# Graph layer: edge messages, degree-scaled aggregation, node MLP, residual, normalisation

A Trainium2 kernel in raw Bass, and a series of changes to it. Each change is traced through the code, then its result is given.

The edge stage walks batches of four tiles. Pool gathers source rows into the `xs` ring, PE and `dve` form and sum messages, `act` scales each sum into `scaled`, and Pool scatters it to `agg_scratch` in HBM. The final tile is summed across partitions on PE and added with an accumulating scatter. The node stage then walks `STEPS` steps of four row groups: `sp` loads `xn` and `ag`, PE runs the two node matrix products, `act`, `dve` and Pool normalise, and `sp` stores `on`. Ordering between engines is by explicit semaphores; `run` unrolls the first rounds and the tail and loops the rest with `Count` values.

## The inputs

The reference program's inputs, by name, type and shape:

~~~text
x: float32 [100000, 128]
src: int32 [50000]
dst: int32 [50000]
edge_attr_64: float32 [50000, 64]
L0_gnn_W1n: float32 [128, 128]
L0_gnn_b1n: float32 [128]
L0_gnn_W2n: float32 [128, 128]
L0_gnn_b2n: float32 [128]
L0_gnn_W1e: float32 [64, 128]
L0_gnn_b1e: float32 [128]
L0_gnn_W2e: float32 [128, 128]
L0_gnn_b2e: float32 [128]
L0_gnn_gin_eps: float32 []
L0_gnn_rms_w: float32 [128]
~~~

## The kernel

This version passes the check below. Parts that the changes do not touch are left out, as marked.

~~~python
import concourse.bass as bass
from concourse import mybir
from contextlib import ExitStack
class Count:
    def __init__(self, i, per, base, first=1):
        self.i, self.per, self.base, self.first = i, per, base, first
    def __add__(self, k):
        return Count(self.i, self.per, self.base + k, self.first)
    def __sub__(self, k):
        return Count(self.i, self.per, self.base - k, self.first)
    def __mul__(self, k):
        return Count(self.i, self.per * k, self.base * k, self.first)
    def __floordiv__(self, k):
        assert self.per % k == 0
        return Count(self.i, self.per // k, self.base // k, self.first)
    def value(self):
        return self.i * self.per + self.base if self.base >= 0 else self.i * self.per - -self.base
def build(nc, x, src, dst, edge_attr, W1n, b1n, W2n, b2n, W1e, b1e, W2e, b2e, gin_eps, rms_w, out):
    f32 = mybir.dt.float32
    bf16 = mybir.dt.bfloat16
    f16 = mybir.dt.float16
    i32 = mybir.dt.int32
    ALU = mybir.AluOpType
    ACT = mybir.ActivationFunctionType
    P = 128
    N, D = x.shape
    E, ED = edge_attr.shape
    RMS_EPS = 1.1920929e-07
    EPS_FLOOR = 1e-12
    LN_EPS = 1e-05
    TB = 4
    W = TB * P
    T = -(-E // P)
    BATCHES = -(-T // TB)
    BATCHES += BATCHES % 2
    CW = BATCHES * TB
    LAST_P = E - (P - 1) * T
    FIN_B, FIN_J = (T - 1) // TB, (T - 1) % TB
    assert 0 < LAST_P < T and FIN_B == BATCHES - 1 and FIN_J < TB - 1
    NO_NODE = 2 * N
    XS = 40
    HQ = 4
    SR = 4
    EB = 4
    DR = 4
    TEMPS = 8
    DRAIN = 7
    XN_FREE = 20
    ROWS = (P - 1) // 16 * 16
    SKIP = 1000000.0
    BIG = 65536.0
    HIGH = -(-N // P)
    HIGH += HIGH % 2
    HCH = -(-HIGH // P)
    DIGIT = 2048
    assert E < 65504 and (N + P) * 2 < 2 ** 24
    NPP = N // P
    NREM = N - NPP * P
    BN = 16
    SPB = BN // TB
    BLOCKS = -(-(NPP + 1) // BN)
    LASTC = NPP - (BLOCKS - 1) * BN
    assert 0 < LASTC < BN
    STEPS = SPB * BLOCKS
    XR, AR = 4, 4
    RR, ZR = 4, 16
    OUT_LAG = 6
    OR = 4
    SPLIT = BLOCKS - 4
    agg_d = nc.dram_tensor("agg_scratch", (N + P, D), f32)
    agg_rows = agg_d[:, :]
    with ExitStack() as ctx:
        def sb(name, shape, dt=f32):
            return ctx.enter_context(nc.sbuf_tensor(name, shape, dt))
        def sem(name):
            return ctx.enter_context(nc.semaphore(name))
        def sems(name, n):
            return [sem(f"{name}{i}") for i in range(n)]
        ident = sb("ident", [P, P])
        iota_i = sb("iota_i", [P, HIGH], i32)
# ... lines 81 to 102 left out
        def sb(name, shape, dt=f32):
            return early.enter_context(nc.sbuf_tensor(name, shape, dt))
# ... lines 105 to 142 left out
        def sb(name, shape, dt=f32):
            return counting.enter_context(nc.sbuf_tensor(name, shape, dt))
# ... lines 145 to 152 left out
        def sb(name, shape, dt=f32):
            return summing.enter_context(nc.sbuf_tensor(name, shape, dt))
# ... lines 155 to 160 left out
        def sb(name, shape, dt=f32):
            return early.enter_context(nc.sbuf_tensor(name, shape, dt))
# ... lines 163 to 166 left out
        sums = sb("sums", [P, 2, TB, D])
        scaled = sb("scaled", [P, SR, TB, D])
        early.close()
        def sb(name, shape, dt=f32):
            return persistent.enter_context(nc.sbuf_tensor(name, shape, dt))
        res = sb("res", [P, RR, TB, D])
        on = sb("on", [P, OR, BN, D])
        xn = sb("xn", [P, XR, BN, D])
        cT = sb("cT", [P, 2, W])
        hn = sb("hn", [P, 2, W])
        xsc = sb("xsc", [P, 2, TB, D])
        ag = sb("ag", [P, AR, BN, D])
        z = sb("z", [P, ZR, TB, D])
        squares = sb("squares", [P, 4, TB, D])
        ssq = sb("ssq", [P, 4, BN])
        rms = sb("rms", [P, 4, TB])
        stats = sb("stats", [P, 2, BN, 6])
        mean2 = sb("mean2", [P, 2, BN])
        apart2 = sb("apart2", [P, 2, BN])
        within = sb("within", [P, 2, BN])
        between = sb("between", [P, 2, BN])
        total = sb("total", [P, 2, BN])
        variance = sb("variance", [P, 2, BN])
        spread = sb("spread", [P, 2, BN])
        neg_mean = sb("neg_mean", [P, 4, BN])
        offset = sb("offset", [P, 4, BN])
        rstd = sb("rstd", [P, 4, BN])
        ps = [ctx.enter_context(nc.psum_tensor(f"bank{i}", [P, 512], f32)) for i in range(8)]
        src_padded = sem("src_padded")
# ... lines 196 to 223 left out
        ends_turned = sem("ends_turned")
        lengths_ready = sem("lengths_ready")
        dd_ready = sem("dd_ready")
        dd_scaled = sem("dd_scaled")
        lists_ready = sem("lists_ready")
        ea_in = sems("ea_in", 2)
        xs_in = sems("xs_in", XS)
        highq_ready = sem("highq_ready")
        picks_ready = sem("picks_ready")
        first_counted = sem("first_counted")
        second_counted = sem("second_counted")
        first_picked = sem("first_picked")
        deg_picked = sem("deg_picked")
# ... lines 237 to 242 left out
        h_ready = sem("h_ready")
        m_done = sem("m_done")
        msg_ready = sem("msg_ready")
        weighed = sem("weighed")
        summed = sem("summed")
        scaled_ready = sem("scaled_ready")
        scattered = sems("scattered", SR)
        fin_summed = sem("fin_summed")
        fin_scaled = sem("fin_scaled")
        fin_added = sem("fin_added")
        xn_in = sems("xn_in", XR)
        ag_in = sems("ag_in", AR)
        ag_first = sems("ag_first", SPB)
        out_sent = sems("out_sent", OR)
        cT_done = sem("cT_done")
        cT_ready = sem("cT_ready")
        hn_done = sem("hn_done")
        hn_ready = sem("hn_ready")
        o_done = sem("o_done")
        w_set = sem("w_set")
# ... lines 263 to 273 left out
        mean_ready = sem("mean_ready")
        spread_ready = sem("spread_ready")
        rstd_ready = sem("rstd_ready")
        fin_ready = sem("fin_ready")
        fin_last = sem("fin_last")
        offset_ready = sem("offset_ready")
        fin_dve = sem("fin_dve")
        sp_passed = sem("sp_passed")
        pool_passed = sem("pool_passed")
        pe_passed = sem("pe_passed")
        block = ctx.enter_context(nc.Block())
        def at(n):
            return n.value() if isinstance(n, Count) else n
        def need(eng, s, value):
            if isinstance(value, Count):
                assert value.per * value.first + value.base > 0
            if not (isinstance(value, int) and value <= 0):
                eng.wait_ge(s, at(value))
        def apart(eng, passed):
            eng.sem_inc(passed, 1)
        def run(eng, total, unroll, step, tail=0, head=1, peel=0, begin=0):
            rounds = total // unroll - peel
            for n in range(begin, head * unroll):
                step(n, n % unroll)
            with eng.Fori(head, rounds) as i:
                for u in range(unroll):
                    step(Count(i, unroll, u, head), u)
            for n in range(rounds * unroll, total + tail):
                step(n, n % unroll)
        def live(n, total):
            return not isinstance(n, int) or 0 <= n < total
        def block_loads(B, ring):
            return (B // ring + 1 + (isinstance(B, int) and B == BLOCKS - 1)) * 16
        def ag_landed(B, slot):
            return block_loads(B, AR) - 16 * (slot == 0)
        def place(n, u):
            return n // SPB, (u // SPB) % XR, (u // SPB) % AR, (u % SPB) * TB
        ZERO_FIRST = 8
        ZERO_AHEAD = len(agg_zeroed)
        ZERO_DMAS = BLOCKS + 2
        EA_TAIL = BATCHES - LAST_P // (EB * TB) * EB
        WEIGHTS = 8
        def ea_rows(b):
            return max(0, min(EB * TB, LAST_P - b * EB * TB))
        def ea_dmas(b):
            return 1 if ea_rows(b) == EB * TB else 3 if ea_rows(b) else 2
        def ea_loaded(b):
            if isinstance(b, Count):
                return (b // (2 * EB) + 1) * 16
            return 16 * sum(ea_dmas(k) for k in range(b // EB % 2, b // EB + 1, 2))
        def plain(b):
            return min(TB, T - 1 - b * TB)
        x_main = x[0:NPP * P, :].rearrange("(p i) d -> p i d", p=P)
        ag_main = agg_d[0:NPP * P, :].rearrange("(p i) d -> p i d", p=P)
        out_main = out[0:NPP * P, :].rearrange("(p i) d -> p i d", p=P)
        @block.sync
        def _(sp):
# ... lines 331 to 337 left out
            def zero(first, last):
                for k in range(first, min(last, BLOCKS)):
                    c, w = k * BN, min(BN, NPP - k * BN)
                    need(sp, agg_zeroed[k % ZERO_AHEAD], 16 * (k // ZERO_AHEAD))
                    sp.dma_start(ag_main[:, c:c + w, :], zeros[:, 0:w, :]).then_inc(agg_zeroed[k % ZERO_AHEAD], 16)
# ... lines 343 to 357 left out
                def rows(lo, hi, n):
                    sp.dma_start(ea[lo:hi, s, 0:n, :].rearrange("p t d -> p (t d)"),
                                 bass.AP(edge_attr.tensor, (lo * T + first) * ED, [[T * ED, hi - lo], [1, n * ED]])
                                 ).then_inc(ea_in[s], 16)
# ... lines 362 to 371 left out
            zero(ZERO_FIRST, BLOCKS)
            sp.dma_start(agg_d[NPP * P:N, :], zeros[0:NREM, 0, :]).then_inc(agg_zeroed[BLOCKS % ZERO_AHEAD], 16)
            sp.dma_start(agg_d[N:N + P, :], zeros[:, 0, :]).then_inc(agg_zeroed[(BLOCKS + 1) % ZERO_AHEAD], 16)
            for b in range(2, -(-BATCHES // EB)):
                edge_loads(b)
            def load_block(tile, slot, whole, view, B, landed):
                if isinstance(B, int) and B == BLOCKS - 1:
                    sp.dma_start(tile[:, slot, 0:LASTC, :], view[:, B * BN:NPP, :]).then_inc(landed, 16)
                    sp.dma_start(tile[0:NREM, slot, LASTC, :], whole[NPP * P:N, :]).then_inc(landed, 16)
                else:
                    sp.dma_start(tile[:, slot, :, :], view[:, bass.ds(at(B * BN), BN), :]).then_inc(landed, 16)
            sp.wait_ge(msg_ready, BATCHES - XN_FREE)
            for B in range(XR):
                load_block(xn, B, x, x_main, B, xn_in[B])
            sp.wait_ge(fin_added, 16)
            for h in range(SPB):
                sp.dma_start(ag[:, 0, h * TB:(h + 1) * TB, :], ag_main[:, h * TB:(h + 1) * TB, :]).then_inc(ag_first[h], 16)
            def node_block(B, u):
                if live(B, BLOCKS):
                    if not isinstance(B, int) or B > 0:
                        need(sp, cT_done, (B - AR + 1) * SPB)
                        load_block(ag, u % AR, agg_d, ag_main, B, ag_in[u % AR])
                    if not isinstance(B, int) or B >= XR:
                        sp.wait_ge(xsc_ready, at((B - XR + 1) * SPB))
                        load_block(xn, u % XR, x, x_main, B, xn_in[u % XR])
                C, o = B - OUT_LAG, (u - OUT_LAG) % OR
                if live(C, BLOCKS):
                    if isinstance(C, int) and C == BLOCKS - 1:
                        for k in range(SPB):
                            c, w = k * TB, min(TB, LASTC - k * TB)
                            sp.wait_ge(fin_ready, C * SPB + k + 1)
                            sp.wait_ge(fin_dve, k + 1)
                            sp.wait_ge(fin_last, C * SPB + min(k + 1, SPB - 1))
                            sp.dma_start(out_main[:, C * BN + c:C * BN + c + w, :], on[:, o, c:c + w, :]
                                         ).then_inc(out_sent[o], 16)
                        sp.dma_start(out[NPP * P:N, :], on[0:NREM, o, LASTC, :]).then_inc(out_sent[o], 16)
                    else:
                        need(sp, fin_ready, (C + 1) * SPB)
                        need(sp, fin_last, (C + 1) * SPB)
                        sp.dma_start(out_main[:, bass.ds(at(C * BN), BN), :], on[:, o, :, :]).then_inc(out_sent[o], 16)
            run(sp, BLOCKS, XR, node_block, tail=OUT_LAG, head=2)
            for o in range(OR):
                blocks = len(range(o, BLOCKS, OR))
                sp.wait_ge(out_sent[o], 16 * (blocks + SPB * int((BLOCKS - 1) % OR == o)))
        @block.gpsimd
        def _(pool):
            pool.memset(src_x[:, LAST_P:CW], 0).then_inc(src_padded, 1)
            pool.memset(ident[:, :], 0.0).then_inc(consts, 1)
            pool.memset(low_m[:, :], 1.0).then_inc(consts, 1)
            pool.memset(up_m[:, :], 1.0).then_inc(consts, 1)
# ... lines 422 to 427 left out
            pool.iota(fin_no_i[:, :], pattern=[[1, 1]], base=N, channel_multiplier=1).then_inc(consts, 1)
            pool.affine_select(out=low_m[:, :], in_=low_m[:, :], compare_op=ALU.is_gt, fill=0.0, base=0,
                               pattern=[[-1, P]], channel_multiplier=1).then_inc(consts, 1)
            pool.affine_select(out=up_m[:, :], in_=up_m[:, :], compare_op=ALU.is_gt, fill=0.0, base=0,
                               pattern=[[1, P]], channel_multiplier=-1).then_inc(consts, 1)
            pool.memset(ones_b[:, :], 1.0).then_inc(consts, 1)
            def gather(t):
                b, j = t // TB, t % TB
                if b == XS - TEMPS and j == 0:
                    pool.wait_ge(lists_ready, 1)
                if b >= XS and j == 0:
                    pool.wait_ge(msg_ready, b - XS + 1)
                pool.indirect_dma_start(out=xs[:, b % XS, j, :], out_offset=None, in_=x,
                                        in_offset=bass.IndirectOffsetOnAxis(ap=src_x[:, t:t + 1], axis=0)
                                        ).then_inc(xs_in[b % XS], 16)
            def scatter(t):
                b, j = t // TB, t % TB
                pool.wait_ge(scaled_ready, t + 1)
                pool.indirect_dma_start(out=agg_rows,
                                        out_offset=bass.IndirectOffsetOnAxis(ap=sca_i[:, t:t + 1], axis=0),
                                        in_=scaled[:, b % SR, j, :], in_offset=None,
                                        bounds_check=N - 1, oob_is_err=False).then_inc(scattered[b % SR], 16)
            pool.wait_ge(src_in, 48)
            ahead = XS * TB
            for t in range(ahead):
                gather(t)
            for k in range(ZERO_AHEAD):
                pool.wait_ge(agg_zeroed[k], 16 * len(range(k, ZERO_DMAS, ZERO_AHEAD)))
            beside = T - 1 - DRAIN * TB
            for t in range(T - 1):
                scatter(t)
                for g in range(t * (T - ahead) // beside, (t + 1) * (T - ahead) // beside):
                    if ahead + g < T:
                        gather(ahead + g)
            for s in range(SR):
                pool.wait_ge(scattered[s], 16 * sum(plain(b) for b in range(s, BATCHES, SR)))
            pool.wait_ge(fin_scaled, 1)
            pool.indirect_dma_start(out=agg_rows, out_offset=bass.IndirectOffsetOnAxis(ap=fin_i[:, 0:1], axis=0),
                                    in_=scaled[:, FIN_B % SR, FIN_J, :], in_offset=None, bounds_check=N + P - 1,
                                    oob_is_err=True, compute_op=ALU.add).then_inc(fin_added, 16)
            def node_step(n, u):
                m, s = n - 6, (u - 6) % 4
                if live(m, STEPS):
                    _, xsl, _, h = place(m, u - 6)
                    pool.wait_ge(rms_ready, at(m + 1))
                    need(pool, z_ready, m - 1)
                    apart(pool, pool_passed)
                    for j in range(TB):
                        last = pool.tensor_scalar(xsc[:, s % 2, j, :], xn[:, xsl, h + j, :], rms[:, s, j:j + 1], 1.0,
                                                  ALU.mult, ALU.mult)
                    last.then_inc(xsc_ready, 1)
                m, v = n - 18, (u - 18) % ZR
                if live(m, STEPS):
                    B, o, h = m // SPB, ((u - 18) // SPB) % OR, ((u - 18) % SPB) * TB
                    share = TB - 1 if not isinstance(B, int) or B < SPLIT else 2 if B < BLOCKS - 1 else 1
                    if h == 0:
                        pool.wait_ge(mean_ready, at(B + 1))
                        pool.wait_ge(rstd_ready, at(B + 1))
                        need(pool, out_sent[o], B // OR * 16)
                        apart(pool, pool_passed)
                    for j in range(share):
                        last = pool.tensor_scalar(on[:, o, h + j, :], z[:, v, j, :],
                                                  neg_mean[:, v // SPB, h + j:h + j + 1],
                                                  rstd[:, v // SPB, h + j:h + j + 1], ALU.add, ALU.mult)
                    last.then_inc(fin_ready, 1)
            run(pool, STEPS, SPB * XR, node_step, tail=18, head=3)
        @block.scalar
        def _(act):
            act.dma_start(dst_x[:, 1:LAST_P + 1], bass.AP(dst.tensor, 0, [[T, P], [1, LAST_P]])).then_inc(dst_in, 16)
            act.wait_ge(dst_padded, 1)
            act.dma_start(dst_x[0:ROWS, LAST_P + 1:T + 2],
                          bass.AP(dst.tensor, LAST_P, [[T, ROWS], [1, T + 1 - LAST_P]])).then_inc(dst_in, 16)
# ... lines 500 to 511 left out
            def spread_high(b, q):
                act.wait_ge(high_spread, at(b + 1))
                need(act, picks_ready, b - HQ + 1)
                act.activation(highq[:, q, :], ps[2][:, :], ACT.Copy).then_inc(highq_ready, 1)
# ... lines 516 to 519 left out
            def count_step(b, u):
                s = u % 2
                need(act, counted, b - 1)
                for j in range(TB):
                    act.activation(steps[:, s, j, :], iota_h[:, 0:P], ACT.Sign,
                                   bias=dst_step[:, bass.ds(at(b * TB + j), 1)]).then_inc(steps_ready, 1)
            run(act, BATCHES, 2, count_step)
            act.wait_ge(dst_in, 48)
# ... lines 528 to 532 left out
            def edge_step(b, u):
# ... lines 534 to 538 left out
                if live(m, BATCHES):
# ... lines 540 to 542 left out
                    for j in range(TB):
                        last = act.activation(ps[6 + r][:, j * P:(j + 1) * P], msg[:, r, j, :], ACT.Copy,
                                              scale=ds[:, r, j:j + 1])
                    last.then_inc(weighed, 1)
                if live(b + 2, BATCHES):
                    spread_high(b + 2, (u + 2) % HQ)
                if live(b, BATCHES):
                    act.wait_ge(h_done, at(b + 1))
                    need(act, m_done, b - 1)
                    act.activation(he[:, u % 2, :], ps[3][:, :], ACT.Relu, bias=b1e_c[:, 0:1]).then_inc(h_ready, 1)
                m, r = b - 2, (u - 2) % 2
                if live(m, BATCHES):
                    act.wait_ge(deg_ready, at(m + 1))
                    act.activation(ds[:, r, :], deg[:, (u - 2) % DR, :], ACT.Sqrt).then_inc(ds_ready, 1)
                m, r, q = b - 5, (u - 5) % 2, (u - 5) % SR
                if live(m, BATCHES):
                    need(act, scattered[q], m // SR * 16 * TB)
                    for j in range(plain(m) if isinstance(m, int) else TB):
                        t = m * TB + j
                        act.wait_ge(summed, at(t + 1))
                        act.activation(scaled[:, q, j, :], sums[:, r, j, :], ACT.Copy, scale=dd[:, bass.ds(at(t), 1)]
                                       ).then_inc(scaled_ready, 1)
            act.wait_ge(dd_scaled, 1)
            act.wait_ge(wts_in, 16 * WEIGHTS)
            run(act, BATCHES, SR, edge_step, tail=5, head=3, peel=1)
            act.wait_ge(fin_summed, 1)
            act.activation(scaled[:, FIN_B % SR, FIN_J, :], ps[2][:, 0:D], ACT.Copy, scale=fin_dd[:, 0:1]
                           ).then_inc(fin_scaled, 1)
            def node_step(n, u):
                k, c = (n - 16) // SPB, ((u - 16) // SPB) % 4
                if u % SPB == 0 and live(k, BLOCKS):
                    act.wait_ge(variance_ready, at(k + 1))
                    need(act, rstd_ready, k - 1)
                    act.activation(spread[:, c % 2, :], variance[:, c % 2, :], ACT.Sqrt, bias=ln_eps[:, 0:1],
                                   scale=1.0 / D).then_inc(spread_ready, 1)
                m, v, s = n - 6, (u - 6) % ZR, (u - 6) % 4
                if live(m, STEPS):
                    act.wait_ge(ssq_ready, at(m + 1))
                    need(act, xsc_ready, m - 3)
                    act.activation(rms[:, s, :], ssq[:, v // SPB, s * TB:s * TB + TB], ACT.Sqrt, bias=rms_eps[:, 0:1],
                                   scale=1.0 / D).then_inc(rms_ready, 1)
                m, s = n - 2, (u - 2) % 2
                if live(m, STEPS):
                    act.wait_ge(cT_done, at(m + 1))
                    need(act, hn_done, m - 1)
                    act.activation(cT[:, s, :], ps[s][:, :], ACT.Copy).then_inc(cT_ready, 1)
                m, s = n - 3, (u - 3) % 2
                if live(m, STEPS):
                    act.wait_ge(hn_done, at(m + 1))
                    need(act, o_done, m - 1)
                    act.activation(hn[:, s, :], ps[2 + s][:, :], ACT.Relu, bias=b1n_c[:, 0:1]).then_inc(hn_ready, 1)
                m, v, s = n - 5, (u - 5) % ZR, (u - 5) % 4
                if live(m, STEPS):
                    act.wait_ge(res_ready, at(m + 1))
                    if s == 0:
                        need(act, variance_ready, m // SPB - 3)
                    for j in range(TB):
                        last = act.activation(squares[:, s, j, :], res[:, s, j, :], ACT.Square,
                                              accum_out=ssq[:, v // SPB, s * TB + j:s * TB + j + 1])
                    last.then_inc(ssq_ready, 1)
                m, v = n - 20, (u - 20) % ZR
                if live(m, STEPS):
                    B, o, h = m // SPB, ((u - 20) // SPB) % OR, ((u - 20) % SPB) * TB
                    share = 1 if not isinstance(B, int) or B < SPLIT else 2 if m < STEPS - 1 else 0
                    act.wait_ge(offset_ready, at(B + 1))
                    if h == 0:
                        need(act, out_sent[o], B // OR * 16)
                    for j in range(TB - share, TB):
                        last = act.activation(on[:, o, h + j, :], z[:, v, j, :], ACT.Identity,
                                              bias=offset[:, v // SPB, h + j:h + j + 1],
                                              scale=rstd[:, v // SPB, h + j:h + j + 1])
                    if share:
                        last.then_inc(fin_last, 1)
            run(act, STEPS, SPB * XR, node_step, tail=20, head=3)
        @block.vector
        def _(dve):
            done = [0]
            def link(ins):
                done[0] += 1
                ins.then_inc(dchain, 1)
                dve.wait_ge(dchain, done[0])
# ... lines 624 to 633 left out
            dve.tensor_copy(dst_hi[:, 0:T], hi_i[:, :])
            dve.tensor_scalar(dst_step[:, 0:T], lo_i[:, :], -1.0, 0.5, ALU.mult, ALU.add).then_inc(dst_cols, 1)
            dve.wait_ge(src_in, 48)
            dve.tensor_scalar(src_hi_i[:, :], src_x[:, :], 7, None, ALU.arith_shift_right)
# ... lines 638 to 640 left out
            def count_step(b, u):
                s = u % 2
                need(dve, counted, b - 1)
                for j in range(TB):
                    dve.tensor_scalar(oh_hi[:, s, j, :], iota_h[:, :], dst_hi[:, bass.ds(at(b * TB + j), 1)], None,
                                      ALU.is_equal).then_inc(high_hot, 1)
# ... lines 647 to 666 left out
            def pick_column(s, q, c):
                return dve.tensor_scalar(picks[:, s, c, :], highq[:, q, :], high_no[:, c:c + 1], None, ALU.is_equal)
            def pick_columns(b):
                dve.wait_ge(highq_ready, b + 1)
                for c in range(HCH):
                    last = pick_column(b % 2, b % HQ, c)
                last.then_inc(picks_ready, 1)
# ... lines 674 to 733 left out
            dve.tensor_scalar(dd[:, :], dd[:, :], eps_inv[:, 0:1], None, ALU.mult)
            dve.tensor_scalar(fin_dd[:, :], fin_dd[:, :], eps_inv[:, 0:1], None, ALU.mult).then_inc(dd_scaled, 1)
            dve.wait_ge(src_cols, 2)
            def degree(b, j):
                if j == 0:
                    dve.wait_ge(first_counted, b + 1)
                    need(dve, ds_ready, b - DR + 1)
                if j == TB // 2:
                    dve.wait_ge(second_counted, b + 1)
                bank, c = ps[j // (TB // 2)], j % (TB // 2) * 2 * P
                return dve.scalar_tensor_tensor(picked[:, j, :, :], iota_h[:, 0:P].unsqueeze(1).to_broadcast([P, 2, P]),
                                                src_lo[:, b * TB + j:b * TB + j + 1],
                                                bank[:, c:c + 2 * P].rearrange("p (d l) -> p d l", l=P),
                                                ALU.is_equal, ALU.mult, accum_out=deg[:, b % DR, j:j + 1])
            def floor_degrees(b):
                dve.wait_ge(deg_picked, b + 1)
                dve.tensor_scalar(deg[:, b % DR, :], deg[:, b % DR, :], 1.0, None, ALU.max).then_inc(deg_floored, 1)
            def invert_degrees(b):
                dve.wait_ge(deg_floored, b + 1)
                dve.reciprocal(deg[:, b % DR, :], deg[:, b % DR, :]).then_inc(deg_ready, 1)
            def sum_tile(b, j):
                s, t = b % 2, b * TB + j
                if j == 0:
                    dve.wait_ge(weighed, b + 1)
                    need(dve, scaled_ready, (b - 1) * TB)
                need(dve, summed, t)
                dve.scalar_tensor_tensor(sums[:, s, j, :], sums[:, (s - (j == 0)) % 2, (j - 1) % TB, :],
                                         cont[:, t:t + 1], ps[6 + s][:, j * P:(j + 1) * P],
                                         ALU.mult, ALU.add).then_inc(summed, 1)
            def messages(b):
                s = b % 2
                short = 16 * (TB - 1 - FIN_J) if b == FIN_B else 0
                dve.wait_ge(xs_in[b % XS], (b // XS + 1) * 16 * TB - short)
                dve.wait_ge(m_done, b + 1)
                need(dve, weighed, b - 1)
                dve.tensor_tensor(msg[:, s, :, :].rearrange("p j d -> p (j d)"), ps[4 + s][:, :],
                                  xs[:, b % XS, :, :].rearrange("p j d -> p (j d)"), ALU.add).then_inc(msg_ready, 1)
            for b in range(BATCHES + 4):
                picking, found, mixed, adding = b + 1 < BATCHES, 0 <= b - 1 < BATCHES, 0 <= b - 2 < BATCHES, b >= 4
# ... lines 773 to 801 left out
            def node_step(n, u):
                m, s = n - 4, (u - 4) % RR
                if live(m, STEPS):
# ... lines 805 to 808 left out
                    dve.tensor_tensor(res[:, s, :, :].rearrange("p j d -> p (j d)"), ps[4 + s % 2][:, :],
                                      xn[:, xsl, h:h + TB, :].rearrange("p j d -> p (j d)"),
                                      ALU.add).then_inc(res_ready, 1)
                k, c = (n - 12) // SPB, ((u - 12) // SPB) % 2
                if u % SPB == 0 and live(k, BLOCKS):
# ... lines 814 to 826 left out
                if live(m, STEPS):
                    dve.wait_ge(res_ready, at(m + 1))
                    need(dve, z_ready, m)
                    dve.tensor_tensor(ps[7][:, :], res[:, s, :, :].rearrange("p j d -> p (j d)"), ps[6][:, :],
                                      ALU.mult).then_inc(q_ready, 1)
                k, c = (n - 13) // SPB, ((u - 13) // SPB) % 4
                if u % SPB == 1 and live(k, BLOCKS):
                    dve.wait_ge(parts_ready, at(k + 1))
                    dve.scalar_tensor_tensor(between[:, c % 2, :], apart2[:, c % 2, :], 32.0, apart2[:, c % 2, :],
                                             ALU.mult, ALU.mult).then_inc(between_ready, 1)
                    need(dve, fin_ready, (k - 3) * SPB)
                    dve.tensor_scalar(neg_mean[:, c, :], mean2[:, c % 2, :], -0.5, None, ALU.mult
# ... lines 839 to 845 left out
                if u % SPB == 3 and live(k, BLOCKS):
                    dve.wait_ge(total_ready, at(k + 1))
                    need(dve, spread_ready, k - 1)
                    dve.scalar_tensor_tensor(variance[:, c % 2, :], ssq[:, c, :], LN_EPS, total[:, c % 2, :],
                                             ALU.mult, ALU.add).then_inc(variance_ready, 1)
                k, c = (n - 17) // SPB, ((u - 17) // SPB) % 4
                if u % SPB == 1 and live(k, BLOCKS):
                    dve.wait_ge(spread_ready, at(k + 1))
                    need(dve, fin_last, (k - 3) * SPB)
                    dve.reciprocal(rstd[:, c, :], spread[:, c % 2, :]).then_inc(rstd_ready, 1)
                k, c = (n - 18) // SPB, ((u - 18) // SPB) % 4
                if u % SPB == 2 and live(k, BLOCKS):
                    dve.wait_ge(rstd_ready, at(k + 1))
                    dve.tensor_tensor(offset[:, c, :], neg_mean[:, c, :], rstd[:, c, :], ALU.mult
                                      ).then_inc(offset_ready, 1)
                m, v = n - 7, (u - 7) % ZR
                if live(m, STEPS):
                    dve.wait_ge(xsc_ready, at(m + 1))
                    dve.wait_ge(q_ready, at(m + 1))
                    need(dve, fin_ready, m - ZR + 1)
                    need(dve, fin_last, m - ZR + 1)
                    dve.tensor_tensor(z[:, v, :, :].rearrange("p j d -> p (j d)"), ps[7][:, :],
                                      xsc[:, v % 2, :, :].rearrange("p j d -> p (j d)"), ALU.add).then_inc(z_ready, 1)
                m, v = n - 18, (u - 18) % ZR
                if isinstance(m, int) and (BLOCKS - 1) * SPB <= m < STEPS:
                    B, o, h = m // SPB, ((u - 18) // SPB) % OR, ((u - 18) % SPB) * TB
                    dve.wait_ge(rstd_ready, B + 1)
                    need(dve, out_sent[o], B // OR * 16)
                    dve.tensor_scalar(on[:, o, h + 1, :], z[:, v, 1, :], neg_mean[:, v // SPB, h + 1:h + 2],
                                      rstd[:, v // SPB, h + 1:h + 2], ALU.add, ALU.mult).then_inc(fin_dve, 1)
            run(dve, STEPS, SPB * XR, node_step, tail=18, head=2)
        @block.tensor
        def _(pe):
            pe.wait_ge(ident_s, 1)
            pe.wait_ge(src_cols, 1)
            for j in range(TB):
# ... lines 882 to 886 left out
            def spread_high(b):
                need(pe, highq_ready, b)
                pe.matmul(ps[2][:, :], ident_h[0:BATCHES, bass.ds(at(b), 1)].to_broadcast([BATCHES, P]), high_b[:, :],
                          start=True, stop=True).then_inc(high_spread, 1)
            for b in range(2):
                spread_high(b)
            def count_step(b, u):
                s = u % 2
                for j in range(TB):
                    pe.wait_ge(high_hot, at(b * TB + j + 1))
                    pe.wait_ge(steps_ready, at(b * TB + j + 1))
                    first = isinstance(b, int) and b == 0 and j == 0
                    end = isinstance(b, int) and b == BATCHES - 1 and j == TB - 1
                    pe.matmul(ps[0][:, :], steps[:, s, j, :], oh_hi[:, s, j, 0:512], start=first, stop=end)
                    last = pe.matmul(ps[1][:, 0:HIGH - 512], steps[:, s, j, :], oh_hi[:, s, j, 512:HIGH],
                                     start=first, stop=end)
                last.then_inc(counted, 1)
# ... lines 904 to 911 left out
            def pick_counts(b, s, half):
                pe.wait_ge(picks_ready, at(b + 1))
                need(pe, deg_picked if half else first_picked, b)
                for j in range(TB // 2):
                    e = (half * TB // 2 + j) * P
                    for c in range(HCH):
                        last = pe.matmul(ps[half][:, j * 2 * P:(j + 1) * 2 * P], picks[:, s, c, e:e + P],
                                         digits[:, c, :, :].rearrange("p d l -> p (d l)"), start=c == 0,
                                         stop=c == HCH - 1)
                last.then_inc(second_counted if half else first_counted, 1)
            def edge_step(b, u):
                s, r = u % 2, (u - 1) % 2
                if live(b, BATCHES):
                    pe.wait_ge(ea_in[u // EB % 2], at(ea_loaded(b)))
                    need(pe, eaT_ready, b)
                    pe.wait_ge(highq_ready, at(b + 2) if live(b + 1, BATCHES) else BATCHES)
                    apart(pe, pe_passed)
                    for j in range(TB):
# ... lines 930 to 957 left out
            pe.matmul(ps[2][:, 0:D], same[:, :], sums[:, FIN_B % 2, FIN_J, :], start=True, stop=True
                      ).then_inc(fin_summed, 1)
            def node_step(n, u):
                m, s = n - 4, (u - 4) % 2
                if live(m, STEPS):
                    need(pe, res_ready, m - 1)
                    pe.matmul(ps[4 + s][:, :], ones_b[:, :], bias[:, 1, :, :].rearrange("p j d -> p (j d)"),
                              start=True, stop=False)
                    pe.wait_ge(hn_ready, at(m + 1))
                    for j in range(TB):
                        last = pe.matmul(ps[4 + s][:, j * P:(j + 1) * P], hn[:, s, j * P:(j + 1) * P], w2n[:, :],
                                         start=False, stop=j == TB - 1)
                    last.then_inc(o_done, 1)
                m, s = n - 1, (u - 1) % 2
                if live(m, STEPS):
                    B, xsl, asl, h = place(m, u - 1)
                    pe.wait_ge(xn_in[xsl], at(block_loads(B, XR)))
                    need(pe, cT_ready, m - 1)
                    for j in range(TB):
                        pe.matmul(ps[s][:, j * P:(j + 1) * P], xn[:, xsl, h + j, :], ident[:, :], is_transpose=True,
                                  start=j == 0, stop=False)
                    if isinstance(m, int) and m < SPB:
                        pe.wait_ge(ag_first[m], 16)
                    else:
                        pe.wait_ge(ag_in[asl], at(ag_landed(B, asl)))
                    for j in range(TB):
                        last = pe.matmul(ps[s][:, j * P:(j + 1) * P], ag[:, asl, h + j, :], ident[:, :],
                                         is_transpose=True, start=False, stop=j == TB - 1)
                    last.then_inc(cT_done, 1)
                m, s = n - 2, (u - 2) % 2
                if live(m, STEPS):
                    pe.wait_ge(cT_ready, at(m + 1))
                    need(pe, hn_ready, m - 1)
                    pe.matmul(ps[2 + s][:, :], w1n[:, :], cT[:, s, :], start=True, stop=True).then_inc(hn_done, 1)
            run(pe, STEPS, SPB * XR, node_step, tail=4)
_INS = ['x', 'src', 'dst', 'edge_attr_64', 'L0_gnn_W1n', 'L0_gnn_b1n', 'L0_gnn_W2n', 'L0_gnn_b2n', 'L0_gnn_W1e',
        'L0_gnn_b1e', 'L0_gnn_W2e', 'L0_gnn_b2e', 'L0_gnn_gin_eps', 'L0_gnn_rms_w']
def kernel(**inputs):
# ... lines 996 to 1001 left out
    for name in _INS:
# ... lines 1003 to 1005 left out
        args.append(nc.dram_tensor(f"in_{name}", a.shape, _mybir.dt.from_np(a.dtype), kind="ExternalInput").ap())
    out = nc.dram_tensor("out_0", arrays["in_x"].shape, _mybir.dt.float32, kind="ExternalOutput").ap()
# ... lines 1008 to 1011 left out
~~~

## The check

Each version is built for the chip and then run in the instruction-level simulator with its race detector on. The run must end, and the outputs must be finite and agree with the reference within bounds. A version can fail by a data race (a PSUM bank conflict among them), a semaphore race, a deadlock, NaN or inf, wrong values, a read of memory that it has not written, or a refusal by the build. The simulator fills memory that was never written with NaN and refuses most reads of bytes that still belong to an earlier tile.

## Change 1, to the kernel above

~~~diff
--- before.py
+++ after.py
@@ -45,6 +45,8 @@
     DR = 4
     TEMPS = 8
     DRAIN = 7
+    RING = 8
+    GATHERS_OUT, SCATTERS_OUT = 4, 3
     XN_FREE = 20
     ROWS = (P - 1) // 16 * 16
     SKIP = 1000000.0
@@ -227,7 +229,7 @@
         dd_scaled = sem("dd_scaled")
         lists_ready = sem("lists_ready")
         ea_in = sems("ea_in", 2)
-        xs_in = sems("xs_in", XS)
+        xs_in = sems("xs_in", RING)
         highq_ready = sem("highq_ready")
         picks_ready = sem("picks_ready")
         first_counted = sem("first_counted")
@@ -246,7 +248,7 @@
         weighed = sem("weighed")
         summed = sem("summed")
         scaled_ready = sem("scaled_ready")
-        scattered = sems("scattered", SR)
+        scattered = sems("scattered", RING)
         fin_summed = sem("fin_summed")
         fin_scaled = sem("fin_scaled")
         fin_added = sem("fin_added")
@@ -321,6 +323,8 @@
             if isinstance(b, Count):
                 return (b // (2 * EB) + 1) * 16
             return 16 * sum(ea_dmas(k) for k in range(b // EB % 2, b // EB + 1, 2))
+        def landed(t):
+            return (t // RING + 1) * 16
         def plain(b):
             return min(TB, T - 1 - b * TB)
         x_main = x[0:NPP * P, :].rearrange("(p i) d -> p i d", p=P)
@@ -437,16 +441,20 @@
                     pool.wait_ge(lists_ready, 1)
                 if b >= XS and j == 0:
                     pool.wait_ge(msg_ready, b - XS + 1)
+                if t >= GATHERS_OUT:
+                    pool.wait_ge(xs_in[(t - GATHERS_OUT) % RING], landed(t - GATHERS_OUT))
                 pool.indirect_dma_start(out=xs[:, b % XS, j, :], out_offset=None, in_=x,
                                         in_offset=bass.IndirectOffsetOnAxis(ap=src_x[:, t:t + 1], axis=0)
-                                        ).then_inc(xs_in[b % XS], 16)
+                                        ).then_inc(xs_in[t % RING], 16)
             def scatter(t):
                 b, j = t // TB, t % TB
                 pool.wait_ge(scaled_ready, t + 1)
+                if t >= SCATTERS_OUT:
+                    pool.wait_ge(scattered[(t - SCATTERS_OUT) % RING], landed(t - SCATTERS_OUT))
                 pool.indirect_dma_start(out=agg_rows,
                                         out_offset=bass.IndirectOffsetOnAxis(ap=sca_i[:, t:t + 1], axis=0),
                                         in_=scaled[:, b % SR, j, :], in_offset=None,
-                                        bounds_check=N - 1, oob_is_err=False).then_inc(scattered[b % SR], 16)
+                                        bounds_check=N - 1, oob_is_err=False).then_inc(scattered[t % RING], 16)
             pool.wait_ge(src_in, 48)
             ahead = XS * TB
             for t in range(ahead):
@@ -459,8 +467,8 @@
                 for g in range(t * (T - ahead) // beside, (t + 1) * (T - ahead) // beside):
                     if ahead + g < T:
                         gather(ahead + g)
-            for s in range(SR):
-                pool.wait_ge(scattered[s], 16 * sum(plain(b) for b in range(s, BATCHES, SR)))
+            for s in range(RING):
+                pool.wait_ge(scattered[s], 16 * len(range(s, T - 1, RING)))
             pool.wait_ge(fin_scaled, 1)
             pool.indirect_dma_start(out=agg_rows, out_offset=bass.IndirectOffsetOnAxis(ap=fin_i[:, 0:1], axis=0),
                                     in_=scaled[:, FIN_B % SR, FIN_J, :], in_offset=None, bounds_check=N + P - 1,
@@ -556,9 +564,9 @@
                     act.activation(ds[:, r, :], deg[:, (u - 2) % DR, :], ACT.Sqrt).then_inc(ds_ready, 1)
                 m, r, q = b - 5, (u - 5) % 2, (u - 5) % SR
                 if live(m, BATCHES):
-                    need(act, scattered[q], m // SR * 16 * TB)
                     for j in range(plain(m) if isinstance(m, int) else TB):
                         t = m * TB + j
+                        need(act, scattered[((u - 5) * TB + j) % RING], landed(t - SR * TB))
                         act.wait_ge(summed, at(t + 1))
                         act.activation(scaled[:, q, j, :], sums[:, r, j, :], ACT.Copy, scale=dd[:, bass.ds(at(t), 1)]
                                        ).then_inc(scaled_ready, 1)
@@ -566,6 +574,7 @@
             act.wait_ge(wts_in, 16 * WEIGHTS)
             run(act, BATCHES, SR, edge_step, tail=5, head=3, peel=1)
             act.wait_ge(fin_summed, 1)
+            act.wait_ge(scattered[(T - 1 - SR * TB) % RING], landed(T - 1 - SR * TB))
             act.activation(scaled[:, FIN_B % SR, FIN_J, :], ps[2][:, 0:D], ACT.Copy, scale=fin_dd[:, 0:1]
                            ).then_inc(fin_scaled, 1)
             def node_step(n, u):
@@ -762,8 +771,8 @@
                                          ALU.mult, ALU.add).then_inc(summed, 1)
             def messages(b):
                 s = b % 2
-                short = 16 * (TB - 1 - FIN_J) if b == FIN_B else 0
-                dve.wait_ge(xs_in[b % XS], (b // XS + 1) * 16 * TB - short)
+                for t in range(b * TB, min(b * TB + TB, T)):
+                    dve.wait_ge(xs_in[t % RING], landed(t))
                 dve.wait_ge(m_done, b + 1)
                 need(dve, weighed, b - 1)
                 dve.tensor_tensor(msg[:, s, :, :].rearrange("p j d -> p (j d)"), ps[4 + s][:, :],
~~~

The change counts gather and scatter completions per tile on eight-entry `xs_in` and `scattered` rings, limits how many are outstanding, and moves the waits in `act` and `dve` to `landed`. Two things are to be checked: whether each `landed` wait, loop `Count` form included, names the semaphore and count of exactly its tile, and whether `act` rewrites each `scaled` slot, the final tile's included, only after its previous scatter landed.

`gather` adds 16 to `xs_in[t % RING]` for tile t, and `landed(t)` is `(t // RING + 1) * 16`, one full increment for tile t and each earlier tile on that entry. Pool waits for t - 4 before gather t and for t - 3 before scatter t. Tile t - 8 has therefore landed first, and no entry has two transfers in flight. Those waits name transfers already issued. In `edge_step` a round advances t by 16, so `((u - 5) * TB + j) % RING` is t % 8. The `Count` grows by 32 a round from a base no lower than -64, hence is at least 32 at round 3. Each wait names its own tile.

`scaled[:, q, j, :]` is reused every `SR * TB` = 16 tiles. `act` waits for `landed(t - SR * TB)` before writing tile t; below t = 16 that value is zero or less and `need` skips it. `plain` ends the loop at tile T - 2, and tile T - 1 has its own wait for T - 17 before its `activation`. Every slot is rewritten after its previous scatter landed.

Verdict: it passes the check.

Result: the version passed the check.

## Change 2, on top of change 1

~~~diff
--- before.py
+++ after.py
@@ -574,7 +574,6 @@
             act.wait_ge(wts_in, 16 * WEIGHTS)
             run(act, BATCHES, SR, edge_step, tail=5, head=3, peel=1)
             act.wait_ge(fin_summed, 1)
-            act.wait_ge(scattered[(T - 1 - SR * TB) % RING], landed(T - 1 - SR * TB))
             act.activation(scaled[:, FIN_B % SR, FIN_J, :], ps[2][:, 0:D], ACT.Copy, scale=fin_dd[:, 0:1]
                            ).then_inc(fin_scaled, 1)
             def node_step(n, u):
~~~

The change removes the `scattered` wait that `act` made between `fin_summed` and its write of the final tile into `scaled`. Two things are to be checked: whether the scatter of tile `T - 1 - SR * TB` has finished reading `scaled[:, FIN_B % SR, FIN_J, :]` before that write, and whether `fin_summed` or the per-tile waits in `edge_step` carry that scatter's completion to `act`.

`plain(FIN_B)` is `FIN_J` tiles, so `edge_step` writes `scaled` up to tile T - 2 and the final tile is written by the `activation` after the loop. Slots repeat every `SR * TB` = 16 tiles, so `scaled[:, FIN_B % SR, FIN_J, :]` was last read by the scatter of tile T - 17. The highest tile that `act` waits for in the loop is T - 18, before writing T - 2. On the entry that T - 17 increments, its last wait was made before writing T - 9 and asked for T - 25. `SCATTERS_OUT` is 3, so T - 18 can have landed with T - 17 still in flight.

`fin_summed` is set by the `pe.matmul` that reads `same` and `sums`. `sum_tile` writes `sums` after waiting on `weighed`, `scaled_ready` and `summed`. `scaled_ready` counts writes that `act` made, not scatters that read them, so none of these carries the completion of T - 17.

The `activation` can thus overwrite the slot while the scatter's DMA is still reading it, with no semaphore between the two.

Verdict: it fails with a data race.

Result: the version failed with a data race.

~~~text
RaceCondition: Single-core race (core 0)
WRITE(scaled) without proper synchronization with prior op READ(scaled) that updates scattered6 to 752, but this WRITE only waited on scattered6 >= 736. The prior op is SDMA packets on SWDGE queue 0 (qPoolDynamic) engines 0,1,2,3,4,5,6,7,8,9,10,11,12,13,14,15 (#765 on engine 0).
Prior Instruction I-3905 :  PL DMACopy out=[dt.float32@agg_scratch_set:[[128, 100128], [1, 128]]] in=[dt.float32@scaled_set+768:[[2048, 128], [1, 128]], dt.int32@sca_i_set+374:[[391, 128], [1, 1]], R[Pool_val_99999_3903]] queue=qPoolDynamic mode=Copy oob_is_err=False cce_op=AluOpType.bypass single_packet=False ant_dge_precooked=False  update:S[scattered6]+=16
[cut]
~~~

## Change 3, to the kernel above

~~~diff
--- before.py
+++ after.py
@@ -490,7 +490,7 @@
                                                   neg_mean[:, v // SPB, h + j:h + j + 1],
                                                   rstd[:, v // SPB, h + j:h + j + 1], ALU.add, ALU.mult)
                     last.then_inc(fin_ready, 1)
-            run(pool, STEPS, SPB * XR, node_step, tail=18, head=3)
+            run(pool, STEPS, SPB * XR, node_step, tail=18, head=2)
         @block.scalar
         def _(act):
             act.dma_start(dst_x[:, 1:LAST_P + 1], bass.AP(dst.tensor, 0, [[T, P], [1, LAST_P]])).then_inc(dst_in, 16)
~~~

The change lowers `head` from 3 to 2 in the `pool` node loop, so one more round of steps runs inside `Fori`. Two things are to be checked: whether every `Count` that `node_step` passes to `need`, including `B // OR * 16` for `out_sent`, is positive at round 2, and whether the looped round gives the slots, shares and waits its unrolled steps had.

With unroll 16, round 2 covers n = 32 to 47. There `rms_ready` is asked for 27 + u and `z_ready` for 25 + u. The block waits are made where h is 0, at u = 2, 6, 10 and 14, which gives B = 4 to 7 and B + 1 = 5 to 8. For these u, `(u - 18) // SPB` is -4 to -1, so `B // OR * 16` has 16 per round and base -16, which is 16 at round 2. At u = 0 and 1 the value would be 0, but h is 8 and 12 there and `need` is not called. Every `Count` passes the assertion.

Slots `s`, `v`, `o` and `xsl` depend only on u, which is n % 16 in both forms. The unrolled `out_sent` value for B = 4 to 7 is also 16. A `Count` B takes share `TB - 1`. The last looped n is at most STEPS - 1, so m is at most STEPS - 19 and B at most BLOCKS - 5, below `SPLIT`, where the integer form gives `TB - 1` too. Pool performs the same writes, waits and increments in the same order.

Verdict: it passes the check.

Result: the version passed the check.
